# A change to a kernel

A Trainium2 kernel in raw Bass. Each change is traced through the code before it is run; then its result is given, and at the end why.

## The inputs

From the reference program:

~~~python
kernel_name = 'mk_flamingo_gated_d4_seqx_r8_2cd954'
~~~

The reference program's inputs, by name, type and shape:

~~~text
x: float32 [32, 64, 256]
ctx_2048: float32 [32, 64, 256]
mask_BxS2_bk0: bool [32, 64]
g_xattn: float32 [4]
g_ffn: float32 [4]
L0_ffn_gate_w: float32 [8, 256]
L0_ffn_w1: float32 [8, 256, 176]
L0_ffn_w3: float32 [8, 256, 176]
L0_ffn_w2: float32 [8, 176, 256]
L0_ffn_sw1: float32 [256, 352]
L0_ffn_sw3: float32 [256, 352]
L0_ffn_sw2: float32 [352, 256]
L1_xattn_Wq: float32 [256, 256]
L1_xattn_Wg: float32 [256, 256]
L1_xattn_bg: float32 [256]
L1_xattn_Wkv: float32 [512, 256]
L1_xattn_Wo: float32 [256, 256]
L1_ffn_router_w: float32 [8, 256]
L1_ffn_gate_w: float32 [8, 512, 256]
L1_ffn_up_w: float32 [8, 512, 256]
L1_ffn_down_w: float32 [8, 256, 512]
L2_xattn_Wq: float32 [256, 256]
L2_xattn_Wk: float32 [64, 256]
L2_xattn_Wv: float32 [64, 256]
L2_xattn_Wfc: float32 [256, 256]
L2_xattn_bfc: float32 [256]
L2_ffn_W1: float32 [7, 256, 256]
L2_ffn_Wg: float32 [7, 256, 256]
L2_ffn_W2: float32 [7, 256, 256]
L2_ffn_Ws1: float32 [256, 256]
L2_ffn_Wsg: float32 [256, 256]
L2_ffn_Ws2: float32 [256, 256]
L2_ffn_gate_w: float32 [256, 7]
L2_ffn_gate_b: float32 [7]
L2_ffn_biases: float32 [7]
L3_xattn_decay: float32 []
L3_xattn_W_in: float32 [256, 256]
L3_xattn_b_in: float32 [256]
L3_xattn_W_out: float32 [256, 256]
L3_xattn_b_out: float32 [256]
L3_xattn_gamma: float32 [256]
L3_xattn_beta: float32 [256]
L3_ffn_w1: float32 [1024, 256]
L3_ffn_w2: float32 [256, 1024]
~~~

## The kernel

This version passes the check below. Parts that the changes do not touch are left out, as marked.

~~~python
from contextlib import ExitStack
import numpy as np
import concourse.bass as bass
from concourse import mybir
ACT = mybir.ActivationFunctionType
ALU = mybir.AluOpType
AX = mybir.AxisListType
F32 = mybir.dt.float32
F32R = mybir.dt.float32r
BF16 = mybir.dt.bfloat16
F16 = mybir.dt.float16
I32 = mybir.dt.int32
# ... lines 13 to 16 left out
D = 256
DC = D // P
BATCH, SEQ = 32, 64
TOK = BATCH * SEQ
TILES = TOK // P
BT = 4
# ... lines 23 to 40 left out
def build_program(nc, io):
    ctx = ExitStack()
    with ctx:
# ... lines 44 to 49 left out
        X = sb("resid", [P, TILES, D])
        ident = sb("ident", [P, P])
# ... lines 52 to 61 left out
        ln_rstd = sb("ln_rstd", [P, TILES])
# ... lines 63 to 80 left out
        bank = [ctx.enter_context(nc.psum_tensor(f"bank{i}", [P, 512], F32)) for i in range(8)]
# ... lines 82 to 109 left out
        class Phase:
# ... lines 111 to 115 left out
            def of(self, names):
                assert len(names.split()) <= len(self.all)
                return self.all[:len(names.split())]
        early, late = Phase("early", 27), Phase("late", 32)
# ... lines 120 to 141 left out
        const_set, gates_set, ident_set = sem("const_set"), sem("gates_set"), sem("ident_set")
# ... lines 143 to 171 left out
        def make_norm(sublayer, parts=None, split=None, turn=0):
# ... lines 173 to 204 left out
            def vector_rest(dve, i, at=0):
                for c in range(DC):
                    dve.wait_ge(n.hi, (n.first_tp + i) * DC + c + 1)
                    dve.tensor_tensor(flat(xlo[:, c:c + 1, ds(i * BLK, BLK)]), bank[at + c][:, :],
                                      flat(xhi[:, c:c + 1, ds(i * BLK, BLK)]).bitcast(F32),
                                      ALU.subtract).then_inc(n.lo, 1)
# ... lines 211 to 229 left out
        scan.loaded, scan.masks, scan.keep, scan.chain = sems("scan", "loaded masks keep chain")
        scan.strip = sb("scan_strip", [P, 2 * BATCH - 2])
        scan.totals = sb("scan_totals", [1, BATCH])
        def make_scan():
# ... lines 234 to 240 left out
            def gpsimd(pool):
                pool.memset(of_row, 0.0).then_inc(scan.masks, 1)
                for h in range(2):
                    pool.wait_ge(scan.masks, 1 + h)
                    pool.affine_select(out=of_row, in_=of_row, compare_op=ALU.not_equal, fill=1.0,
                                       base=1 - SEQ * (h + 1), pattern=[[1, SEQ]], channel_multiplier=1).then_inc(scan.masks, 1)
# ... lines 247 to 250 left out
            def vector_powers(dve):
                dve.wait_ge(scan.keep, 1)
                dve.wait_ge(scan.masks, 3)
# ... lines 254 to 278 left out
        RING = 4
# ... lines 280 to 287 left out
        def layer0_attention(before, done):
# ... lines 289 to 294 left out
            low_max, bias, total, inv, scale = lay(RING), lay(2), lay(RING), lay(2), lay(2)
# ... lines 296 to 312 left out
            def gpsimd(pool):
# ... lines 314 to 322 left out
                for i in range(BLOCKS):
                    pool.wait_ge(norm.stat, (i + 1) * 2 * BT)
# ... lines 325 to 330 left out
            def scalar(act):
                scalar_in(act, 0, 0)
                def step(t, k):
                    j = k % 2
                    if inside(t - 2):
# ... lines 336 to 338 left out
                        act.activation(probT[:, j, :], TURN[j][:, 0:P], ACT.Copy, scale=gates[:, 0:1]).then_inc(s.probT, 1)
# ... lines 340 to 354 left out
            def vector(dve):
                def stats(i):
# ... lines 357 to 359 left out
                    for k in range(BT):
                        t = i * BT + k
                        dve.wait_ge(norm.stat, i * 2 * BT + BT)
                        dve.bn_aggr(ln_mv[:, t, :], ln_stat[:, t, :]).then_inc(norm.stat, 1)
                def masks():
# ... lines 365 to 373 left out
                def step(t, k):
# ... lines 375 to 378 left out
                    if inside(t):
# ... lines 380 to 382 left out
                        dve.tensor_reduce(low_max[:, k:k + 1], SCORE[j][:, 0:P], AX.X, ALU.max, negate=True).then_inc(s.soft, 1)
# ... lines 384 to 386 left out
                    if inside(t):
                        dve.wait_ge(s.soft, t * SOFT + 1)
                        dve.tensor_scalar(bias[:, j:j + 1], low_max[:, k:k + 1], D ** -0.5, None, ALU.mult).then_inc(s.soft, 1)
                    if inside(t - 2):
                        dve.wait_ge(s.sums, t * 2 - 3)
                        dve.scalar_tensor_tensor(scale[:, j:j + 1], low_max[:, k2:k2 + 1], BARRED / 16, inv[:, j:j + 1], ALU.is_lt, ALU.mult).then_inc(s.sums, 1)
                        dve.wait_ge(s.out, t - 1)
                        dve.wait_ge(s.sums, t * 2 - 2)
                        dve.scalar_tensor_tensor(x_tile(t - 2), OUT[j][:, 0:D], scale[:, j:j + 1], x_tile(t - 2), ALU.mult, ALU.add).then_inc(done, 1)
# ... lines 396 to 409 left out
            def tensor(pe):
                tensor_in(pe, 0, 0)
                def step(t, k):
# ... lines 413 to 425 left out
                    if inside(t - 1):
                        hold(pe, s.exp, t)
                        pe.transpose(TURN[1 - j][:, 0:P], prob[:, 1 - j, :], ident[:, :]).then_inc(s.probT_ps, 1)
# ... lines 429 to 438 left out
        def make_router(name, use, lay, experts, w_rows, dram_w, dram_b=None, dram_bias=None):
# ... lines 440 to 469 left out
            def vector_weights(dve):
# ... lines 471 to 481 left out
                dve.tensor_tensor(w_lo[:, :, 0:E], src, w_hi[:, :, 0:E].bitcast(F32), ALU.subtract).then_inc(r.w, 1)
# ... lines 483 to 514 left out
        gated_sems = sems("gated", "raw raw_late zeroed shared hi lo hi0 lo0 kept0 kept1 shift mask ranks chain which")
# ... lines 516 to 518 left out
        def make_ternary():
# ... lines 520 to 567 left out
            def vector(dve, i, op):
# ... lines 569 to 573 left out
                else:
                    dve.wait_ge(below_there, 6 * i + 2 * m + h + 1)
                    dve.scalar_tensor_tensor(to, src, above[:, m, n:n + 1], to, ALU.is_gt, ALU.subtract).then_inc(tern, 1)
# ... lines 577 to 628 left out
        IN_RING, OUT_RING, AHEAD_IN = 7, 4, 4
# ... lines 630 to 646 left out
        def make_sorter(E, K, NT, EACH, use, gate, router, small, lay, p, rows, columns, biased, everywhere=False):
# ... lines 648 to 680 left out
            def vector_choose(dve, between=lambda x: None):
                link = links[0]
                dve.wait_ge(router.kept, router.all_kept)
                if biased:
                    link(dve.tensor_tensor(logits, logits, router.bias_in[:, 0:1, :].to_broadcast([P, TILES, E]), ALU.add))
                    link(dve.tensor_reduce(best, logits, AX.X, ALU.max))
                    dve.tensor_tensor(logits, logits, over_experts(best), ALU.subtract).then_inc(router.soft, 1)
# ... lines 688 to 708 left out
                if not biased:
                    dve.tensor_tensor(ex[:, 1:K, :], peak[:, 1:K, :], peak[:, 0:1, :].to_broadcast([P, K - 1, TILES]), ALU.subtract).then_inc(router.soft, 1)
# ... lines 711 to 756 left out
            def vector_slots(dve):
# ... lines 758 to 769 left out
                dve.tensor_tensor(o.token, slot, pad, ALU.subtract).then_inc(p.slots, 1)
# ... lines 771 to 852 left out
        def sorted_experts(name, sublayer, split, turn, gate, before, done, g, experts, top, inner, shared_inner, router_args, at,
# ... lines 854 to 930 left out
            shift = lay(TILES)
# ... lines 932 to 936 left out
            def scalar_norm(act, i):
                act.wait_ge(p.shift, i + 1)
                if i >= 2:
                    act.wait_ge(p.kept[i % 2], 16 * (i // 2))
                for k in range(BT):
                    t = i * BT + k
                    act.activation(through[i % 2][:, k, :], X[:, t, :], ACT.Identity, scale=ln_rstd[:, t:t + 1],
                                   bias=shift[:, t:t + 1]).then_inc(norm.xn, 1)
            def vector_shift(dve, i):
                tiles = slice(i * BT, (i + 1) * BT)
                dve.wait_ge(norm.rstd, sublayer * TILES + (i + 1) * BT)
                dve.scalar_tensor_tensor(shift[:, tiles], ln_mv[:, tiles, 0], -1.0, ln_rstd[:, tiles], ALU.mult, ALU.mult).then_inc(p.shift, 1)
# ... lines 949 to 1019 left out
            def gpsimd(pool):
                pool.wait_ge(*before)
                pool.sem_clear(early.range)
                router.gpsimd(pool)
                for i in range(BLOCKS):
                    pool.wait_ge(norm.stat, sublayer * 2 * TILES + (i + 1) * 2 * BT)
# ... lines 1026 to 1035 left out
                pool.tensor_tensor(slo[:, :], raw_s, shi[:, :].bitcast(F32), ALU.subtract).then_inc(p.lo0, 1)
                for n in range(STAGES):
                    e = ORDER[n]
                    pool.wait_ge(p.hi, HIGH_PARTS * (n + 1))
                    for h in range(LOW_PARTS):
                        here = slice(e * EACH + h * EACH // LOW_PARTS, e * EACH + (h + 1) * EACH // LOW_PARTS)
                        pool.tensor_tensor(rlo[:, here], staging[:, n % STAGES, h * EACH // LOW_PARTS:(h + 1) * EACH // LOW_PARTS],
                                           rhi[:, here].bitcast(F32), ALU.subtract).then_inc(p.lo, 1)
# ... lines 1044 to 1063 left out
                for j in range(NT):
                    pool.wait_ge(s.lo, j + 1)
                    if j == 0:
                        pool.sem_clear(late.range)
# ... lines 1068 to 1073 left out
            def scalar(act):
                act.wait_ge(*before)
# ... lines 1076 to 1101 left out
                for j in range(NT + 2):
# ... lines 1103 to 1115 left out
                    if j >= 2:
# ... lines 1117 to 1120 left out
                        act.activation(y_out[:, i % OUT_RING, :], bank[6 + i % 2][:, 0:D], ACT.Copy,
                                       scale=got[:, i % IN_RING, D + 1:D + 2]).then_inc(s.out, 1)
# ... lines 1123 to 1132 left out
            def vector_choose(dve):
# ... lines 1134 to 1151 left out
                dve.tensor_tensor(ex[:, 1:K, :], peak[:, 1:K, :], peak[:, 0:1, :].to_broadcast([P, K - 1, TILES]), ALU.subtract).then_inc(router.soft, 1)
# ... lines 1153 to 1187 left out
            def vector_low_weights(dve, n):
                here = slice(ORDER[n] * EACH, (ORDER[n] + 1) * EACH)
                dve.wait_ge(p.hi, HIGH_PARTS * (n + 1))
                dve.tensor_tensor(rlo[:, here], staging[:, n % STAGES, :], rhi[:, here].bitcast(F32), ALU.subtract).then_inc(p.lo_late, 1)
            def vector_low(dve, j):
                dve.wait_ge(s.hi, j + 1)
                dve.tensor_copy(dest[:, j:j + 1], got[:, j % IN_RING, D:D + 1])
                dve.tensor_tensor(xT_lo[:, j % 2].rearrange("p c n -> p (c n)"), bank[j % 2][:, 0:DC * P],
                                  xT_hi[:, j % 2].rearrange("p c n -> p (c n)").bitcast(F32), ALU.subtract).then_inc(s.lo, 1)
            def vector(dve):
                dve.wait_ge(*before)
                for i in range(BLOCKS):
                    for t in range(i * BT, (i + 1) * BT):
                        next_stat(dve, t)
                    dve.wait_ge(norm.stat, sublayer * 2 * TILES + i * 2 * BT + BT)
                    for t in range(i * BT, (i + 1) * BT):
                        dve.bn_aggr(ln_mv[:, t, :], ln_stat[:, t, :]).then_inc(norm.stat, 1)
# ... lines 1205 to 1213 left out
                for u in range(UNITS):
# ... lines 1215 to 1220 left out
                    dve.tensor_tensor(whole_lo[0:m, u % 2, :], act_s[0:m, u % 2, :], whole_hi[0:m, u % 2, :].bitcast(F32),
                                      ALU.subtract).then_inc(p.alo, 1)
# ... lines 1223 to 1231 left out
                for j in range(NT + 1):
# ... lines 1233 to 1237 left out
                    if j >= 1:
# ... lines 1239 to 1241 left out
                        dve.tensor_tensor(aT_lo[0:KR, i % 2].rearrange("p c n -> p (c n)"), bank[4 + i % 2][0:KR, 0:DC * P],
                                          aT_hi[0:KR, i % 2].rearrange("p c n -> p (c n)").bitcast(F32), ALU.subtract).then_inc(s.alo, 1)
# ... lines 1244 to 1246 left out
                for c in range(TILES // 2 + 1):
                    if c < TILES // 2:
                        dve.wait_ge(s.pair, c + 1)
                        dve.tensor_tensor(flat(X[:, 2 * c:2 * c + 2, :]), flat(X[:, 2 * c:2 * c + 2, :]), two(c, 0), ALU.add).then_inc(s.acc, 1)
# ... lines 1251 to 1254 left out
                dve.sem_inc(done, TILES)
# ... lines 1256 to 1303 left out
            def tensor(pe):
                pe.wait_ge(*before)
# ... lines 1306 to 1417 left out
        def layer1_attention(before, done):
# ... lines 1419 to 1421 left out
            AUG = P + HC
# ... lines 1423 to 1428 left out
            summary = lay(2, 2, DC, AUG)
            gate, scaled = lay(2, D), lay(2, D)
# ... lines 1431 to 1469 left out
            def gpsimd(pool):
# ... lines 1471 to 1480 left out
                pool.wait_ge(*before)
# ... lines 1482 to 1486 left out
            def scalar(act):
# ... lines 1488 to 1493 left out
                def step(t, k):
# ... lines 1495 to 1503 left out
                    if inside(t):
                        act.wait_ge(s.keyq_ps, t + 1)
                        act.activation(neg[:, j, :], KEYQ[:, :], ACT.Relu, scale=-1.0).then_inc(s.neg, 1)
                        act.wait_ge(s.neg, t + 1)
                        act.activation(grown[:, j, :], neg[:, j, :], ACT.Exp, scale=-1.0).then_inc(s.grown, 1)
                        act.wait_ge(s.val_ps, t + 1)
                        act.activation(values[:, j, :, 0:P], VAL[:, 0:D].rearrange("p (c e) -> p c e", c=DC), ACT.Copy).then_inc(s.values, 1)
                        act.activation(gate[:, j, :], VAL[:, D:2 * D], ACT.Tanh, scale=0.5).then_inc(s.gate, 1)
# ... lines 1512 to 1514 left out
            def vector_bias(dve):
# ... lines 1516 to 1526 left out
                dve.scalar_tensor_tensor(bias_parts, bias_part[:, 2, :], ident[0:3, 2:3], bias_parts, ALU.mult, ALU.add).then_inc(s.parts, 1)
            def vector(dve):
                dve.wait_ge(*before)
# ... lines 1530 to 1535 left out
                def step(t, k):
# ... lines 1537 to 1550 left out
                    if inside(t - 2):
                        dve.wait_ge(s.out, t - 1)
                        dve.scalar_tensor_tensor(x_tile(t - 2), OUT[:, D:2 * D], gates[:, 1:2], x_tile(t - 2), ALU.mult, ALU.add).then_inc(done, 1)
# ... lines 1554 to 1583 left out
            def tensor(pe):
# ... lines 1585 to 1592 left out
                pe.wait_ge(*before)
# ... lines 1594 to 1653 left out
        quant_sems = sems("quant", "chain scale shifted tp turned")
        def make_quant(use, lay, scratch, dst):
            n = Names()
            n.chain, n.scale, n.shifted, n.tp, n.turned = quant_sems
# ... lines 1658 to 1661 left out
            def vector(dve, norm, i, tiles):
# ... lines 1663 to 1665 left out
                dve.tensor_reduce(peak, tiles[:, :, :], AX.X, ALU.max, apply_absolute_value=True).then_inc(n.chain, 1)
# ... lines 1667 to 1669 left out
                dve.reciprocal(rate[:, block], n.step[:, block]).then_inc(n.scale, 1)
                dve.wait_ge(n.scale, g + 1)
# ... lines 1672 to 1684 left out
            def scalar(act, i):
                act.wait_ge(n.tp, n.first + i + 1)
                for c in range(DC):
                    act.activation(dst[:, c, i * BLK:(i + 1) * BLK], bank[6 + c][:, :], ACT.Copy, bias=-MAGIC).then_inc(n.turned, 1)
# ... lines 1689 to 1693 left out
        def layer1_experts(before, done):
# ... lines 1695 to 1753 left out
            shift, peak_x, step, rate_x, square = lay(TILES), lay(BT), lay(TILES), lay(TILES), lay(BT)
# ... lines 1755 to 1780 left out
            def gpsimd(pool):
                pool.wait_ge(*before)
                pool.sem_clear(late.range)
# ... lines 1784 to 1803 left out
            def scalar_norm(act, i):
                act.wait_ge(p.shift, i + 1)
# ... lines 1806 to 1808 left out
                for k in range(BT):
                    t = i * BT + k
                    act.activation(through[i % 2][:, k, :], X[:, t, :], ACT.Identity, scale=ln_rstd[:, t:t + 1],
                                   bias=shift[:, t:t + 1]).then_inc(norm.xn, 1)
# ... lines 1813 to 1831 left out
            def scalar_shift(act, j):
# ... lines 1833 to 1835 left out
                act.activation(shifted[:, j % 2, :], prod[:, j % 4, :], ACT.Copy, scale=rate[:, j:j + 1], bias=MAGIC).then_inc(s.shifted, 1)
            def scalar_back(act, j):
# ... lines 1838 to 1840 left out
                act.activation(wholeT[:, j % 2, :], bank[5 + j % 2][:, :], ACT.Copy, bias=-MAGIC).then_inc(s.wholeT, 1)
            def scalar_out(act, j):
# ... lines 1843 to 1846 left out
                act.activation(y_out[:, j % OUT_RING, :], bank[7][:, 0:D], ACT.Copy, scale=out_scale[:, j:j + 1]).then_inc(s.out, 1)
            def scalar(act):
                act.wait_ge(*before)
# ... lines 1850 to 1877 left out
            def vector_shift(dve, i):
                tiles = slice(i * BT, (i + 1) * BT)
                dve.wait_ge(norm.rstd, 3 * TILES + (i + 1) * BT)
                dve.scalar_tensor_tensor(shift[:, tiles], ln_mv[:, tiles, 0], -1.0, ln_rstd[:, tiles], ALU.mult, ALU.mult).then_inc(p.shift, 1)
# ... lines 1882 to 1885 left out
            def vector_rows(dve, i):
# ... lines 1887 to 1901 left out
                dve.tensor_scalar(row_out[:, i % 2, :, 0:D // 2].bitcast(BF16), rounded[:, i % 2, :, :], MAGIC, None, ALU.subtract).then_inc(p.rowed, 1)
# ... lines 1903 to 1921 left out
            def vector_tile(dve, link, j):
# ... lines 1923 to 1934 left out
                dve.tensor_reduce(peak[:, j:j + 1], prod[:, j % 4, :], AX.X, ALU.max, apply_absolute_value=True).then_inc(s.peak, 1)
# ... lines 1936 to 1941 left out
            def vector(dve):
                dve.wait_ge(*before)
# ... lines 1944 to 1966 left out
                dve.sem_inc(done, TILES)
# ... lines 1968 to 2013 left out
            def tensor(pe):
                pe.wait_ge(*before)
# ... lines 2016 to 2051 left out
        def layer2_attention(before, done):
# ... lines 2053 to 2062 left out
            AUG = 16
# ... lines 2064 to 2075 left out
            bias = lay(D)
# ... lines 2077 to 2123 left out
            def early_vector(dve):
# ... lines 2125 to 2130 left out
                dve.tensor_scalar(bias, raw_b, gates[:, 2:3], None, ALU.mult).then_inc(s.bias, 1)
# ... lines 2132 to 2140 left out
            def gpsimd(pool):
# ... lines 2142 to 2152 left out
                def biased(h):
                    for e in range(PT):
                        t = h * PT + e
                        pool.wait_ge(norm.xn, norm.first * BT + t + 1)
                        pool.tensor_tensor(x_tile(t), x_tile(t), bias, ALU.add).then_inc(s.biased, 1)
# ... lines 2158 to 2166 left out
                pool.wait_ge(*before)
                pool.sem_clear(early.range)
                norm.gpsimd_stats(pool)
                pool.wait_ge(s.bias, 1)
# ... lines 2171 to 2197 left out
            def scalar(act):
# ... lines 2199 to 2218 left out
                def step(i, x):
                    if inside(i, x, UNITS):
                        act.wait_ge(s.shifted, i * ROUND + x + 1)
                        act.activation(prob[:, x % 2, :], score[:, x % 2, :], ACT.Exp, scale=HD ** -0.5).then_inc(s.exp, 1)
# ... lines 2223 to 2246 left out
            def tensor_summary(pe):
# ... lines 2248 to 2256 left out
                for j, w in enumerate((raw_in, raw_out)):
                    for c in range(DC):
                        for a in range(DC):
                            tp = pe.transpose(bank[j][:, c * D + a * P:c * D + (a + 1) * P], w[:, a, c * P:(c + 1) * P], ident[:, :])
                tp.then_inc(weight.turned, 1)
                pe.wait_ge(m.kept, 1)
                for c in range(DC):
                    tp = pe.transpose(bank[6][:, D + c * BATCH:D + (c + 1) * BATCH], pooled_rows[:, c * P:(c + 1) * P], ident[0:BATCH, 0:BATCH])
# ... lines 2265 to 2280 left out
            def vector(dve):
                dve.wait_ge(*before)
# ... lines 2283 to 2286 left out
                def step(i, x):
# ... lines 2288 to 2290 left out
                    if inside(i, x, UNITS):
# ... lines 2292 to 2294 left out
                        dve.tensor_reduce(top[:, x % 2, :], got, AX.X, ALU.max).then_inc(s.top, 1)
# ... lines 2296 to 2298 left out
                        dve.tensor_tensor(score[:, x % 2, :].rearrange("p (g k) -> p g k", g=GROUPS), got,
                                          top[:, x % 2, :].unsqueeze(2).to_broadcast([P, GROUPS, SEQ]), ALU.subtract).then_inc(s.shifted, 1)
# ... lines 2301 to 2308 left out
                    if x % 4 == 2 and inside(i, x - 10, UNITS):
# ... lines 2310 to 2312 left out
                        dve.scalar_tensor_tensor(x_tile(t), OUT[:, 2 * P:2 * P + D], gates[:, 2:3], x_tile(t), ALU.mult, ALU.add).then_inc(done, 1)
                        hold(dve, done, before[1] + t + 1)
                        next_stat(dve, t)
                over_units(dve, step, 10)
            def tensor_context(pe, h, at):
# ... lines 2318 to 2322 left out
                for c in range(DC):
                    for e in range(PT):
                        tp = pe.transpose(IN[:, (c * PT + e) * P:(c * PT + e + 1) * P], ctx_in[:, at * PT + e, c * P:(c + 1) * P], ident[:, :])
                tp.then_inc(s.ctx_ps, 1)
            def tensor_tokens(pe, h, at):
# ... lines 2328 to 2333 left out
                for c in range(DC):
                    for e in range(PT):
                        tp = pe.transpose(IN[:, (c * PT + e) * P:(c * PT + e + 1) * P], xn[:, at * PT + e, c * P:(c + 1) * P], ident[:, :])
# ... lines 2337 to 2371 left out
            def tensor(pe):
                pe.wait_ge(s.fold, 2 * DC)
                for c in range(DC):
                    for a in range(DC):
                        pe.transpose(bank[0][:, c * D + a * P:c * D + (a + 1) * P], raw_q[:, a, c * P:(c + 1) * P], ident[:, :])
                for m in range(2):
                    for a in range(DC):
                        pe.transpose(bank[1][:, m * D + a * P:m * D + (a + 1) * P], fold_f[:, a, m, :], ident[:, :])
                for j, w in enumerate((raw_k, raw_v)):
                    for c in range(DC):
                        at = (j * DC + c) * GD
                        tp = pe.transpose(bank[2][:, at:at + GD], w[0:GD, c * P:(c + 1) * P], ident[0:GD, 0:GD])
# ... lines 2384 to 2392 left out
                def step(i, x):
                    if inside(i, x - 1, UNITS):
# ... lines 2395 to 2399 left out
                        for c in range(SC):
                            mm = pe.matmul(READ[c * 2 * AUG:(c + 1) * 2 * AUG, pair * P:(pair + 1) * P], vblk[:, slot, c, :],
                                           probT[:, (x - 1) % 2, c * P:(c + 1) * P], start=True, stop=True, skip_group_check=True)
                        if pair == PAIRS - 1:
                            mm.then_inc(s.readT_ps, 1)
                    if inside(i, x, UNITS):
                        hold(pe, s.exp, i * ROUND + x + 1)
                        for c in range(SC):
                            tp = pe.transpose(TURN[:, c * P:(c + 1) * P], prob[:, x % 2, c * P:(c + 1) * P], ident[:, :])
# ... lines 2409 to 2411 left out
                    if x % 4 == 1 and inside(i, x - 5, UNITS):
                        t = nth(i, x - 5, TILE_U)
                        hold(pe, s.readT, 2 * nth(i, x - 5, TILE_U) + 2)
                        if not isinstance(t, int) or t:
                            hold(pe, done, before[1] + t)
                        for j in range(2):
                            for m in range(PAIRS):
                                at = (j * PAIRS + m) * P
                                tp = pe.transpose(OUT[:, at:at + P], readT[:, j, m * P:(m + 1) * P], ident[:, :])
                        tp.then_inc(s.read, 1)
                    if x % 4 == 3 and inside(i, x - 7, UNITS):
                        hold(pe, s.att, nth(i, x - 7, TILE_U) + 1)
                        for j in range(2):
                            tp = pe.transpose(OUT[:, j * P:(j + 1) * P], attended[:, j], ident[:, :])
# ... lines 2426 to 2435 left out
        def layer2_experts(before, done):
# ... lines 2437 to 2449 left out
            (
                p.raw, p.raw_late, _, p.shared, p.hi, p.lo, p.hi0, p.lo0, p.kept0, p.kept1, p.shift,
# ... lines 2452 to 2458 left out
            ) = early.of("up1 up2 silu hid ahi alo down hot "
# ... lines 2460 to 2499 left out
            shift = lay(TILES)
# ... lines 2501 to 2517 left out
            def gpsimd_weights(pool, e):
# ... lines 2519 to 2525 left out
                for h in range(PIECES):
                    here, there = slice(e * EACH + h * PIECE, e * EACH + (h + 1) * PIECE), slice(h * PIECE, (h + 1) * PIECE)
                    pool.wait_ge(p.hi, e * PIECES + h + 1)
                    pool.tensor_tensor(rlo[:, here], staging[:, e % STAGES, there], rhi[:, here].bitcast(F32), ALU.subtract).then_inc(p.lo, 1)
# ... lines 2530 to 2536 left out
            def sync(sp):
                router.sync(sp)
                sp.wait_ge(*before)
# ... lines 2540 to 2547 left out
            def gpsimd(pool):
                pool.wait_ge(*before)
                pool.sem_clear(late.range)
# ... lines 2551 to 2553 left out
                pool.tensor_tensor(slo[:, :], raw_s[:, :], shi[:, :].bitcast(F32), ALU.subtract).then_inc(p.lo0, 1)
                def low(u):
                    pool.wait_ge(p.ahi, u + 1)
                    pool.tensor_tensor(whole_lo[:, u % 2, :], act_s[:, u % 2, :], whole_hi[:, u % 2, :].bitcast(F32),
                                       ALU.subtract).then_inc(p.alo, 1)
# ... lines 2559 to 2578 left out
            def scalar_norm(act, i):
                act.wait_ge(p.shift, i + 1)
                if i >= 2:
                    act.wait_ge(p.kept[i % 2], 16)
                for k in range(BT):
                    t = i * BT + k
                    act.activation(through[i % 2][:, k, :], X[:, t, :], ACT.Identity, scale=ln_rstd[:, t:t + 1],
                                   bias=shift[:, t:t + 1]).then_inc(norm.xn, 1)
# ... lines 2587 to 2591 left out
            def scalar(act):
                act.wait_ge(*before)
# ... lines 2594 to 2642 left out
            def vector_low(dve, j):
                dve.wait_ge(s.hi, j + 1)
                dve.tensor_tensor(xT_lo[:, j % 2].rearrange("p c n -> p (c n)"), bank[j % 2][:, 0:DC * P],
                                  xT_hi[:, j % 2].rearrange("p c n -> p (c n)").bitcast(F32), ALU.subtract).then_inc(s.lo, 1)
# ... lines 2647 to 2652 left out
            def vector_shared(dve, b):
                dve.wait_ge(p.down, (b + 1) * IC)
                for k in range(BT):
                    t = b * BT + k
                    dve.scalar_tensor_tensor(X[:, t, :], bank[4 + k // 2][:, k % 2 * D:k % 2 * D + D], GATE, X[:, t, :],
                                             ALU.mult, ALU.add).then_inc(p.acc, 1)
            def vector(dve):
                dve.wait_ge(*before)
                norm.vector_means(dve)
                for i in range(BLOCKS):
                    dve.wait_ge(norm.rstd, norm.all_there - TILES + (i + 1) * BT)
                    tiles = slice(i * BT, (i + 1) * BT)
                    dve.scalar_tensor_tensor(shift[:, tiles], ln_mv[:, tiles, 0], -1.0, ln_rstd[:, tiles], ALU.mult, ALU.mult).then_inc(p.shift, 1)
# ... lines 2666 to 2691 left out
                for j in range(NT + 1):
# ... lines 2693 to 2697 left out
                    if j >= 1:
                        i = j - 1
                        dve.wait_ge(s.ahi, i + 1)
                        dve.tensor_tensor(aT_lo[:, i % 2].rearrange("p c n -> p (c n)"), bank[4 + i % 2][:, 0:IC * P],
                                          aT_hi[:, i % 2].rearrange("p c n -> p (c n)").bitcast(F32), ALU.subtract).then_inc(s.alo, 1)
# ... lines 2703 to 2707 left out
                dve.sem_inc(done, TILES)
# ... lines 2709 to 2720 left out
            def tensor_down(pe, u):
                b, q = divmod(u, IC)
                hold(pe, p.alo, u + 1)
                for k in range(BT):
# ... lines 2725 to 2727 left out
                    for a, w in ((whole_hi, shi), (whole_hi, slo), (whole_lo, shi)):
                        mm = pe.matmul(bank[4 + k // 2][:, k % 2 * D:k % 2 * D + D], a[:, u % 2, k * P:(k + 1) * P], down_w(w, q),
                                       start=q == 0 and k % 2 == 0 and n == 0, stop=q == IC - 1 and n == 2, skip_group_check=True)
                        n += 1
                mm.then_inc(p.down, 1)
            def tensor_in(pe, j):
# ... lines 2734 to 2736 left out
                for c in range(DC):
                    tp = pe.transpose(bank[j % 2][:, c * P:(c + 1) * P], got[:, j % GATHERS, c * P:(c + 1) * P], ident[:, :])
                tp.then_inc(s.in_ps, 1)
            def tensor(pe):
                pe.wait_ge(*before)
# ... lines 2742 to 2770 left out
                for j in range(NT + 2):
# ... lines 2772 to 2784 left out
                    if 1 <= j <= NT:
# ... lines 2786 to 2789 left out
                        for c in range(IC):
                            tp = pe.transpose(bank[4 + i % 2][:, c * P:(c + 1) * P], act32[:, i % 2, c * P:(c + 1) * P], ident[:, :])
# ... lines 2792 to 2807 left out
        def make_whole_weights():
# ... lines 2809 to 2845 left out
            def vector_means(dve):
# ... lines 2847 to 2849 left out
                link(dve.tensor_reduce(w.mean, all_sums.rearrange("p (q m) -> p m q", m=2), AX.X, ALU.add))
# ... lines 2851 to 2853 left out
            def vector_op(m, op):
                def step(dve):
# ... lines 2856 to 2858 left out
                    elif op == 1:
                        link(dve.tensor_scalar(tern[:, m, :], v, MAGIC, -1.0, ALU.subtract, ALU.max))
# ... lines 2861 to 2863 left out
            w.vector_steps = [vector_means] + [vector_op(m, op) for m in range(2) for op in range(3)]
            def tensor_turn(pe):
                for q in range(4):
                    m, half = divmod(q, 2)
                    pe.wait_ge(whole.tern, was.tern + m + 1)
                    for j in range(IC):
                        at = j * D + half * P if m == UP else (j % 2) * I + (half * IC // 2 + j // 2) * P
                        tp = pe.transpose(bank[q][:, :].bitcast(BF16)[:, j * P:(j + 1) * P], tern[:, m, at:at + P], identb[:, :])
                    tp.then_inc(whole.w_tp, 1)
            def scalar_keep(act):
                for q in range(4):
                    act.wait_ge(whole.w_tp, was.w_tp + q + 1)
                    to = w.up[:, q, :] if q < 2 else flat(w.down[:, q % 2 * IC // 2:(q % 2 + 1) * IC // 2, :])
                    act.activation(to, bank[q][:, :].bitcast(BF16), ACT.Copy).then_inc(whole.w, 1)
            w.sync, w.scalar_size, w.sync_sizes, w.tensor_turn, w.scalar_keep = sync, scalar_size, sync_sizes, tensor_turn, scalar_keep
            return w
        whole_weights = Names()
        def layer3_attention(before, done):
            whole_weights.made = make_whole_weights()
            whole = whole_weights.made
            lay = Layout()
            lay.at = whole.small
            summary = router_rows["f0"][0:BATCH, :]
            stat, mean_var, var_eps, rstd, shift = lay(TILES, 6), lay(TILES, 2), lay(TILES), lay(TILES), lay(TILES)
# ... lines 2888 to 2901 stand in the diff
                sp.dma_start(affine[:, 0, :], io["L3_xattn_gamma"].partition_broadcast(P)).then_inc(weight.loaded, 16)
                sp.dma_start(affine[:, 1, :], io["L3_xattn_beta"].partition_broadcast(P)).then_inc(weight.loaded, 16)
            def vector_affine(dve):
                dve.wait_ge(weight.loaded, was.loaded + 16 * 2)
                dve.tensor_scalar(gain, affine[:, 0, :], gates[:, 3:4], None, ALU.mult).then_inc(s.affine, 1)
                dve.tensor_scalar(offset, affine[:, 1, :], gates[:, 3:4], None, ALU.mult).then_inc(s.affine, 1)
            layer3_lead.sync, layer3_lead.sync_sizes, layer3_lead.scalar_size = lead_sync, whole.sync_sizes, whole.scalar_size
            layer3_lead.vector_steps = whole.vector_steps + [vector_affine]
            def sync(sp):
                pass
            def gpsimd(pool):
                pool.memset(spread, 0.0).then_inc(s.masks, 1)
                pool.wait_ge(s.masks, 1)
                at = spread.rearrange("r k (h t) -> r k h t", h=2)
                pool.affine_select(out=at, in_=at, compare_op=ALU.not_equal, fill=1.0, base=0,
                                   pattern=[[2, TILES], [1, 2], [0, SEQ]], channel_multiplier=-1).then_inc(s.masks, 1)
                pool.wait_ge(*before)
                norm.gpsimd_stats(pool)
                pool.wait_ge(s.affine, 2)
                def block(i):
                    hold(pool, s.normed, i * BT + BT)
                    tiles = X[:, ds(i * BT, BT), :]
                    pool.tensor_tensor(tiles, tiles, offset.unsqueeze(1).to_broadcast([P, BT, D]), ALU.add).then_inc(s.offset, 1)
                    hold(pool, s.stat, i * 2 * BT + 2 * BT)
                    at = ds(i * BT, BT)
                    pool.tensor_scalar(var_eps[:, at], mean_var[:, at, 1], LN_EPS, 1.0, ALU.add, ALU.mult).then_inc(s.rstd, 1)
                    hold(pool, s.rstd, i * 2 + 1)
                    pool.tensor_tensor(rstd[:, at], var_eps[:, at], neg_half[:, 0:BT], ALU.pow).then_inc(s.rstd, 1)
                for i in range(BLOCKS):
                    block(i)
            def scalar(act):
# ... lines 2933 to 2939 stand in the diff
            def vector(dve):
                dve.wait_ge(*before)
                norm.vector_means(dve)
                def shifts(i):
                    tiles = slice(i * BT, (i + 1) * BT)
                    dve.wait_ge(norm.rstd, norm.all_there - TILES + (i + 1) * BT)
                    dve.scalar_tensor_tensor(shift[:, tiles], ln_mv[:, tiles, 0], -1.0, ln_rstd[:, tiles], ALU.mult, ALU.mult).then_inc(s.affine, 1)
# ... lines 2947 to 2959 stand in the diff
                        dve.bn_aggr(mean_var[:, t, :], stat[:, t, :]).then_inc(s.stat, 1)
                def outputs(i):
                    dve.wait_ge(s.rstd, i * 2 + 2)
                    dve.wait_ge(s.offset, i + 1)
# ... lines 2964 to 2974 stand in the diff
                    for k in range(BT):
                        dve.wait_ge(norm.stat, 7 * 2 * TILES + i * 2 * BT + k + 1)
                        dve.bn_aggr(ln_mv[:, i * BT + k, :], ln_stat[:, i * BT + k, :]).then_inc(norm.stat, 1)
                shifts(0)
                shifts(1)
                for i in range(BLOCKS + 1):
                    if i < BLOCKS:
                        sums(i)
                    if i + 2 < BLOCKS:
                        shifts(i + 2)
                    if i:
                        outputs(i - 1)
            def tensor(pe):
# ... lines 2988 to 3000 stand in the diff
            I = 1024
            IC = I // P
            HALF = I // 2
            UP = 0
            weights = whole_weights.made
            up_w, down_w, out_factor = weights.up, weights.down, weights.out_factor
            lay = Layout()
            lay.at = weights.free
            norm = make_norm(7)
            gelu_scale, shift = lay(TILES), lay(TILES)
            hidden, shifted, wholeT = lay(2, I), lay(2, I), lay(2, I, dt=BF16)
            xqT = lay(DC, TOK, dt=BF16)
            quant = make_quant(0, lay, flat(shifted), xqT)
            peak, unit, rate, out_scale = lay(2), lay(2), lay(2), lay(BT)
            s = Names()
            (
                s.raw, s.size, s.total, s.chain, s.ternary, s.tern, s.shifted, s.w_tp, s.w, s.up, s.relu, s.once,
                s.prod, s.peak, s.pair, s.rate, s.turned, s.wholeT, s.down, s.acc
            ) = whole_sems
            was = whole_used
            stored = sem("stored")
            through = (xn, ctx_sb)
            def sync(sp):
                with sp.Fori(0, BLOCKS) as i:
                    sp.wait_ge(s.acc, was.acc + i * BT + BT)
                    sp.dma_start(block_of(io["out"], i), X[:, ds(i * BT, BT), :]).then_inc(stored, 16)
                sp.wait_ge(stored, 16 * BLOCKS)
            def gpsimd(pool):
                for i in range(BLOCKS):
                    pool.wait_ge(norm.stat, 7 * 2 * TILES + (i + 1) * 2 * BT)
                    norm.gpsimd_rstd(pool, i)
            def scalar_norm(act, i):
# ... lines 3033 to 3035 left out
                for k in range(BT):
                    t = i * BT + k
                    act.activation(through[i % 2][:, k, :], X[:, t, :], ACT.Identity, scale=ln_rstd[:, t:t + 1],
                                   bias=shift[:, t:t + 1]).then_inc(norm.xn, 1)
            def vector_offset(dve, i):
                tiles = slice(i * BT, (i + 1) * BT)
                dve.wait_ge(norm.rstd, norm.all_there - TILES + (i + 1) * BT)
                dve.scalar_tensor_tensor(shift[:, tiles], ln_mv[:, tiles, 0], -1.0, ln_rstd[:, tiles], ALU.mult, ALU.mult).then_inc(s.chain, 1)
            def scalar_gelu(act, T, k):
                act.wait_ge(s.up, was.up + T + 1)
                act.wait_ge(s.shifted, was.shifted + T - 1)
                for h in range(2):
                    act.activation(hidden[:, k % 2, h * HALF:(h + 1) * HALF], bank[2 * (k % 2) + h][:, :], ACT.Gelu,
                                   scale=gelu_scale[:, ds(T, 1)]).then_inc(s.relu, 1)
            def scalar_back(act, T, k):
                act.wait_ge(s.turned, was.turned + T + 1)
                for h in range(2):
                    act.activation(wholeT[:, k % 2, h * HALF:(h + 1) * HALF], bank[4 + h][:, :], ACT.Copy, bias=-MAGIC).then_inc(s.wholeT, 1)
            def vector_peak(dve, T, k):
                j = slice(k % 2, k % 2 + 1)
                dve.wait_ge(s.relu, was.relu + T * 2 + 2)
                dve.tensor_reduce(peak[:, j], hidden[:, k % 2, :], AX.X, ALU.max, apply_absolute_value=True).then_inc(s.peak, 1)
# ... lines 3058 to 3079 left out
            def tensor_turn(pe, T, k):
                hold(pe, s.shifted, was.shifted + T + 1)
                for c in range(IC):
                    tp = pe.transpose(bank[4 + c // 4][:, c % 4 * P:(c % 4 + 1) * P], shifted[:, k % 2, c * P:(c + 1) * P], ident[:, :])
# ... lines 3084 to 3096 left out
            def scalar(act):
# ... lines 3098 to 3107 left out
                def step(i, more):
                    for k in range(BT):
                        T = i * BT + k
# ... lines 3111 to 3114 left out
            def vector(dve):
                dve.wait_ge(*before)
# ... lines 3117 to 3125 left out
                def step(i, more):
                    for k in range(BT):
                        T = i * BT + k
# ... lines 3129 to 3138 left out
                dve.sem_inc(done, TILES)
            def tensor(pe):
# ... lines 3141 to 3147 left out
                def step(i, more):
                    for k in range(BT):
                        T = i * BT + k
# ... lines 3151 to 3158 left out
        done = sem("done")
        makers = [layer0_attention, layer0_experts, layer1_attention, layer1_experts,
                  layer2_attention, layer2_experts, layer3_attention, layer3_experts]
        sublayers = [make((done, j * TILES), done) for j, make in enumerate(makers)]
# ... lines 3163 to 3217 left out
~~~

## The check

Each version is built for the chip and then run in the instruction-level simulator with its race detector on. The run must end, and the outputs must be finite and agree with the reference within bounds. A version can fail by a data race, a semaphore race, a deadlock, NaN or inf, wrong values, a read of memory that it has not written, or a refusal by the build. The simulator fills memory that was never written with NaN and refuses most reads of bytes that still belong to an earlier tile.

## Change 1, to the kernel above

~~~diff
--- before.py
+++ after.py
@@ -2888,14 +2888,16 @@
             affine, gain, offset = lay(2, D), lay(D), lay(D)
             assert lay.at <= whole.free, lay.at
             lay.at = whole.free
-            y = lay(TILES, D)
-            scaled = lay(2, BT, D)
+            normed = lay(TILES, D)
             spread = lay(TILES, P)[0:BATCH]
+            SUMS = 8
             norm = make_norm(6)
+            def y(t):
+                return bank[4 + t % SUMS // 2][:, t % 2 * D:t % 2 * D + D]
             s = Names()
             (
-                s.masks, s.spread, s.normed, s.y, s.stat, s.rstd, s.affine, s.offset, s.scaled
-            ) = late.of("masks spread normed y stat rstd affine offset scaled")
+                s.masks, s.spread, s.normed, s.stat, s.rstd, s.affine, s.offset, s.scaled
+            ) = late.of("masks spread normed stat rstd affine offset scaled")
             was = count_weights(loaded=16 * 2, turned=0, ready=0)
             def lead_sync(sp):
                 whole.sync(sp)
@@ -2933,7 +2935,7 @@
                 def norm_block(i):
                     act.wait_ge(s.affine, 3 + i)
                     for t in range(i * BT, (i + 1) * BT):
-                        act.activation(y[:, t, :], X[:, t, :], ACT.Identity, scale=ln_rstd[:, t:t + 1], bias=shift[:, t:t + 1]).then_inc(s.normed, 1)
+                        act.activation(normed[:, t, :], X[:, t, :], ACT.Identity, scale=ln_rstd[:, t:t + 1], bias=shift[:, t:t + 1]).then_inc(s.normed, 1)
                 for i in range(BLOCKS):
                     norm_block(i)
                 whole.scalar_keep(act)
@@ -2947,13 +2949,8 @@
                 def sums(i):
                     for k in range(BT):
                         t = i * BT + k
-                        dve.wait_ge(s.spread, t // 2 + 1)
-                        dve.wait_ge(s.normed, t + 1)
-                        dve.tensor_tensor(y[:, t, :], y[:, t, :], bank[6 + k // 2][:, k % 2 * D:k % 2 * D + D], ALU.add).then_inc(s.y, 1)
-                    for k in range(BT):
-                        t = i * BT + k
-                        dve.wait_ge(s.y, t + 1)
-                        dve.bn_stats(stat[:, t, :], y[:, t, :]).then_inc(s.stat, 1)
+                        dve.wait_ge(s.spread, t + 1)
+                        dve.bn_stats(stat[:, t, :], y(t)).then_inc(s.stat, 1)
                     for k in range(BT):
                         t = i * BT + k
                         dve.wait_ge(s.stat, i * 2 * BT + k + 1)
@@ -2964,11 +2961,11 @@
                     dve.wait_ge(s.affine, 2)
                     for k in range(BT):
                         t = i * BT + k
-                        dve.scalar_tensor_tensor(scaled[:, i % 2, k, :], y[:, t, :], mean_var[:, t, 0:1], gain, ALU.subtract, ALU.mult).then_inc(s.scaled, 1)
+                        dve.scalar_tensor_tensor(y(t), y(t), mean_var[:, t, 0:1], gain, ALU.subtract, ALU.mult).then_inc(s.scaled, 1)
                     for k in range(BT):
                         t = i * BT + k
                         dve.wait_ge(s.scaled, t + 1)
-                        dve.scalar_tensor_tensor(X[:, t, :], scaled[:, i % 2, k, :], rstd[:, t:t + 1], X[:, t, :], ALU.mult, ALU.add).then_inc(done, 1)
+                        dve.scalar_tensor_tensor(X[:, t, :], y(t), rstd[:, t:t + 1], X[:, t, :], ALU.mult, ALU.add).then_inc(done, 1)
                     for k in range(BT):
                         dve.wait_ge(done, before[1] + i * BT + k + 1)
                         next_stat(dve, i * BT + k)
@@ -2988,13 +2985,12 @@
                 pe.wait_ge(*before)
                 pe.wait_ge(s.masks, 2)
                 for t in range(TILES):
-                    k = t % BT
-                    if t >= BT and k % 2 == 0:
-                        pe.wait_ge(s.y, t - BT + 2)
-                    mm = pe.matmul(bank[6 + k // 2][:, k % 2 * D:k % 2 * D + D], spread[:, t, :], summary, start=True, stop=True)
-                    if k % 2:
-                        mm.then_inc(s.spread, 1)
-                    if t == BT - 1:
+                    if t >= SUMS:
+                        pe.wait_ge(done, before[1] + t - SUMS + 1)
+                    pe.wait_ge(s.normed, t + 1)
+                    pe.matmul(y(t), ident[:, :], normed[:, t, :], start=True, stop=False, skip_group_check=True)
+                    pe.matmul(y(t), spread[:, t, :], summary, start=False, stop=True, skip_group_check=True).then_inc(s.spread, 1)
+                    if t == SUMS - 1:
                         whole.tensor_turn(pe)
             return sync, gpsimd, scalar, vector, tensor
         def layer3_experts(before, done):
~~~

### Trace

1. The diff, hunk by hunk.
 - Hunk 1 drops the SBUF buffers `y` and `scaled`, adds `normed = lay(TILES, D)`, and defines `y(t)` as half a PSUM bank, `bank[4 + t % SUMS // 2]`, with `SUMS = 8`. It removes semaphore `s.y`.
 - Hunk 2 makes ScalarE write `normed[:, t, :]`.
 - Hunk 3 removes the DVE add and its waits on `s.normed` and `s.y`. `bn_stats` now reads `y(t)` after `s.spread >= t + 1`.
 - Hunk 4 has the output step scale `y(t)` in place in PSUM and then add it into X.
 - Hunk 5 gives TensorE two matmuls per tile (identity times `normed`, spread times `summary`), an `s.spread` increment on every tile, a reuse wait on `done`, and `tensor_turn` after tile 7.

2. Indices. `%` and `//` bind equally and from the left, so the bank is 4 + (t % 8) // 2. Tiles 0 and 1 lie in bank 4 at columns 0:256 and 256:512. Tiles 2 and 3 are in bank 5, 6 and 7 in bank 7, 8 and 9 again in bank 4, and 14 and 15 in bank 7. Each output is 256 fp32, or 1 KiB, inside one bank. In bounds.

3. Accumulation. Does the `start=True` of tile 1 spoil tile 0 in bank 4? The Trainium skill's PSUM page says the first matmul clears the written bits of the whole bank but not its data, and that matmuls complete in program order. Tile 0's second matmul, `start=False, stop=True`, precedes tile 1's first. Only one group is open at a time and tile 0's data stays. The spread matmul finds set bits from the identity matmul and adds. Values are `normed + spread.T @ summary`, the old sum.

4. Operands. `ident` is [128, 128], so identity transposed times `normed[:, t, :]` is a [128, 256] result. `spread` and `summary` both hold 32 partitions. On DVE, `y(t)` is the single PSUM tensor input; `gain`, X and the scalar columns are in SBUF. The PSUM write is fp32, a legal 4-byte write. The in-place step is element by element over the same range. Legal.

5. Who writes `normed`? ScalarE `norm_block` writes tile t and increments `s.normed`; `pe.wait_ge(s.normed, t + 1)` stands before the read. `normed` has 16 slots and is never reused here. X is read by ScalarE before Pool adds `offset` behind `hold(pool, s.normed, i * BT + BT)`, and the DVE outputs still wait on `s.offset`. The removed `s.normed` wait on DVE is covered through PE's wait. Closed.

6. Deadlock trial, with 16 tiles and 4 blocks.
 - DVE does `shifts(0)`, `shifts(1)`, `sums(0)` (spread 1 to 4), `shifts(2)`, `sums(1)` (spread 5 to 8), `shifts(3)`, `outputs(0)`. PE reaches spread 8 without any reuse wait on `done`, so `outputs(0)` raises `done` by 4.
 - PE at t = 8 to 11 waits for `done` + 1 to + 4, which that supplies. `sums(2)` wants spread 9 to 12, and `outputs(1)` follows.
 - PE at t = 12 to 15 waits for + 5 to + 8, given by `outputs(1)` before `sums(3)`. The last trip does `outputs(3)`.
 - `tensor_turn` waits on the ternary values, which belong to the lead's `vector_steps`; the lines that call those are left out. No cycle appears in the printed lines.

7. Space and names. SBUF loses `scaled` (2 * 4 * 256 fp32, 8 KiB per partition), and `normed` replaces `y` at the same size. `late.of` asks for eight of 32 names. The tuple has eight targets. Closed.

8. Same bytes reused. At t = 8, `pe.wait_ge(done, before[1] + t - SUMS + 1)` requires done + 1, which is fired by the X update of tile 0, the last reader of `y(0)`. Its bytes are free. For t = 15 the wait is + 8, which covers tile 7. Bytewise, the reuse is ordered.

9. The same bank, though. May PE write bank 4 while DVE reads it? After tile 0, `.then_inc(s.spread, 1)` makes `s.spread` 1. DVE's `dve.wait_ge(s.spread, t + 1)` for t = 0 passes and `dve.bn_stats(stat[:, t, :], y(t))` reads bank 4, columns 0:256, on all partitions. PE for t = 1 waits only for `s.normed >= 2`, raised by ScalarE, and then writes bank 4, columns 256:512. Nothing makes PE wait for `bn_stats` of tile 0, and nothing makes DVE wait for tile 1.
 The old code incremented `s.spread` only `if k % 2`, after both halves, and waited for `s.y >= t - BT + 2` before rewriting a bank, which kept each bank with one engine at a time. That protection went with the removed lines.

10. Does a disjoint half make it safe? The PSUM page says that a TensorE write and a VectorE read of one bank and quadrant collide even at disjoint columns, raise `PSUM_COLLISION` and return wrong data, and that guards belong to the bank. All four quadrants are shared here. The overlap is plausible in time: PE starts tile 1 as soon as its normalised row is ready, while DVE starts reading tile 0 at that same stage.

11. Reuse repeats it. At t = 8, done + 1 releases PE into bank 4, columns 0:256. DVE's next instruction in the second loop of `outputs(0)` is the X update of tile 1, reading bank 4, columns 256:512. PE holds no wait on done + 2 until t = 9. The same occurs for tiles 10, 12 and 14 with banks 5, 6 and 7.

12. Remaining places. `tensor_turn` uses banks 0 to 3, apart from `y`. The in-place DVE writes of `outputs(0)` touch banks 4 and 5 after PE has finished tiles 0 to 3 there, and PE returns only at t = 8, behind `done`. The wait on `s.scaled` orders the second DVE pass behind the first.

13. Weighing. Values, counts, space and progress close. The fault met first is the unordered PE write of tile 1 against the DVE `bn_stats` of tile 0 in bank 4, repeated for every even and odd pair and on bank reuse. The bytes are disjoint, so the failure rests on the bank rule being applied, as the check's conflict class indicates. The forecast is a PSUM bank conflict, with a pass left if only byte overlap is tested.

Verdict before the run: it fails with a data race (chance of passing: 29 in 100).

### Result

The version failed with a data race.

~~~text
PsumBankConflict: PSUM bank conflict (core 0): DVE READ(bank4) and the earlier PE WRITE(bank4) both use PSUM bank 4, partitions 0-31, and nothing orders them: the earlier instruction is PE instruction #4583 and engine DVE is only synchronized with PE instructions through #4582.
Prior Instruction I-22376 :  PE Matmult wait:S[late_2]>=2 out=[dt.float32@bank4_set+256:[[512, 128], [1, 256]]] in=[dt.float32@work_set+7956:[[19600, 128], [1, 256]], dt.float32@ident_set:[[128, 128], [1, 128]]] start_tensor_calc=True stop_tensor_calc=False tile_size=(128, 128) tile_position=(0, 0) 
Current Instruction I-9222 : DVE BNStats wait:S[late_1]>=1 out=[dt.float32@work_set+6407:[[19600, 128], [1, 6]]] in=[dt.float32@bank4_set:[[512, 128], [1, 256]]]  update:S[late_3]++1
~~~

## Trying a fix

Steps 9 and 11 found it. PE #4583, waiting on `late_2` (`s.normed`), is tile 1's identity matmul at `bank4_set+256`; `late_1` (`s.spread`) at 1 covers only #4582. A repair must hand over whole banks, both when filled and when reused.

~~~diff
--- before.py
+++ after.py
@@ -2950,5 +2950,5 @@
                     for k in range(BT):
                         t = i * BT + k
-                        dve.wait_ge(s.spread, t + 1)
+                        dve.wait_ge(s.spread, t // 2 + 1)
                         dve.bn_stats(stat[:, t, :], y(t)).then_inc(s.stat, 1)
                     for k in range(BT):
@@ -2986,9 +2986,11 @@
                 pe.wait_ge(s.masks, 2)
                 for t in range(TILES):
-                    if t >= SUMS:
-                        pe.wait_ge(done, before[1] + t - SUMS + 1)
+                    if t >= SUMS and t % 2 == 0:
+                        pe.wait_ge(done, before[1] + t - SUMS + 2)
                     pe.wait_ge(s.normed, t + 1)
                     pe.matmul(y(t), ident[:, :], normed[:, t, :], start=True, stop=False, skip_group_check=True)
-                    pe.matmul(y(t), spread[:, t, :], summary, start=False, stop=True, skip_group_check=True).then_inc(s.spread, 1)
+                    mm = pe.matmul(y(t), spread[:, t, :], summary, start=False, stop=True, skip_group_check=True)
+                    if t % 2:
+                        mm.then_inc(s.spread, 1)
                     if t == SUMS - 1:
                         whole.tensor_turn(pe)
~~~

DVE now enters a bank only after the odd tile's last matmul, and PE reenters at tiles 8, 10, 12 and 14 only after 2, 4, 6 and 8 X updates. `outputs(0)` and `outputs(1)` supply those counts before `sums(2)` and `sums(3)` need the new pairs, so no cycle arises. Space is unchanged. The remaining risk is a hidden user of banks 4 and 5 or of the reused SBUF in left-out lines; a pass is likely. Chance of passing: 87 in 100.

The patched version passed the check.

The pass confirms that, in the simulator, handing tiles over in pairs, one whole bank at a time, orders both the first fill and the reuse; the patched version was not run on a chip. The patch cures the fault and keeps the rest of the change. It gives up the overlap in which DVE took statistics of an even tile while PE filled the odd one. The reuse hunk was not tested alone, so the run does not prove it was needed.

## Why change 1 failed

The rule that decides the case, in the message and in the Trainium skill's PSUM page, is that two engines may not use one PSUM bank and 32-partition quadrant at once, whatever the columns. Before the change, `if k % 2` on the increment and `pe.wait_ge(s.y, t - BT + 2)` passed whole banks.

A chip would be harmed where the two accesses overlap in time: the page gives `PSUM_COLLISION` and wrong reads.

The trace in hindsight. The forecast of the trace was right, and step 9 decided it by naming the pair that the message reports. The result settles the doubt in step 13, "a pass left if only byte overlap is tested": the check goes by bank and partitions, not by bytes.

Step 11's second place, PE at t = 8 after done + 1 while DVE may still read tile 1, was not reached by the failing run. The code supports it, and the patched version closes it by waiting for done + 2. Step 6's clearance of `tensor_turn` rested on left-out lines; the patched version keeps that call in the same place and passed.

To carry over. When a change lets two of TensorE, ScalarE and VectorE share a PSUM bank, check that each hand-over, in both directions, covers every access to that bank in the same 32-partition quadrant, because disjoint columns do not separate two engines.
